# Group-scale step of the main block rescheduled: variance matmul, scale computation and tap preparation moved across the PE, Vector and Scalar queues, one tap schedule for every step, and a semaphore renamed

A Trainium2 kernel in raw Bass, reviewed for correctness before it was run.

## The reference

~~~python
import numpy as np
import jax
import jax.numpy as jnp
def _softmax(x, axis=-1):
    return jax.nn.softmax(x, axis=axis)
def _gelu(x):
    return jax.nn.gelu(x, approximate=True)
def _silu(x):
    return jax.nn.silu(x)
def _sigmoid(x):
    return jax.nn.sigmoid(x)
def _layernorm(x, axis=-1, eps=1e-5):
    m = jnp.mean(x, axis=axis, keepdims=True)
    v = jnp.var(x, axis=axis, keepdims=True)
    return (x - m) / jnp.sqrt(v + eps)
def _scatter_add(tgt, idx, src, axis=0):
    return tgt.at[idx].add(src)
def _segment_sum(src, seg, n):
    return jax.ops.segment_sum(src, seg, n)
kernel_name = 'mk_conv_preact_d2_conv_nchw96_4a6551'
def setup_inputs(seed: int = 0):
    np.random.seed(seed)
    _w = jnp.asarray
    def _rec_inputs():
        import jax
        import jax.numpy as jnp
        _gk = jax.random.key(seed)
        x = -4.65e-05 + 0.9999 * jax.random.normal(jax.random.fold_in(_gk, 1), (32, 96, 128, 128), jnp.float32)
        return x
    x = _rec_inputs()
    def _L0_conv_setup():
        import jax, jax.numpy as jnp
        import numpy as np
        DIM = 96
        K = 3
        STRIDE = 1
        PAD = 1
        RED = 4
        BN_EPS = 1e-05
        def _dynamic_weight(x, w1, gamma, beta, running_mean, running_var, w2, b2):
            pooled = jnp.mean(x, axis=(2, 3))
            h1 = pooled @ w1.T
            h1 = (h1 - running_mean) * jax.lax.rsqrt(running_var + BN_EPS) * gamma + beta
            h1 = jax.nn.sigmoid(h1)
            wdyn = h1 @ w2.T + b2
            return wdyn.reshape(x.shape[0], DIM, K, K)
        def _per_sample_depthwise(x, weight, bias):
            def one(xi, wi):
                out = jax.lax.conv_general_dilated(xi[None], wi[:, None], window_strides=(STRIDE, STRIDE), padding=[(PAD, PAD), (PAD, PAD)], dimension_numbers=('NCHW', 'OIHW', 'NCHW'), feature_group_count=DIM)
                return out[0]
            y = jax.vmap(one)(x, weight)
            return y + bias[None, :, None, None]
        key = jax.random.key(seed)
        ks = jax.random.split(key, 8)
        b, c, h, w = (32, DIM, 128, 128)
        cr = DIM // RED
        return {'x': jax.random.normal(ks[0], (b, c, h, w), jnp.float32), 'w1': jax.random.normal(ks[1], (cr, c), jnp.float32) * 0.1, 'gamma': jnp.ones((cr,), jnp.float32), 'beta': jnp.zeros((cr,), jnp.float32), 'running_mean': jax.random.normal(ks[2], (cr,), jnp.float32) * 0.1, 'running_var': jax.random.uniform(ks[3], (cr,), jnp.float32, 0.5, 1.5), 'w2': jax.random.normal(ks[4], (DIM * K * K, cr), jnp.float32) * 0.1, 'b2': jax.random.normal(ks[5], (DIM * K * K,), jnp.float32) * 0.1, 'bias': jnp.zeros((DIM,), jnp.float32)}
    _L0_conv_all = _L0_conv_setup()
    _L0_conv_in = {k: v for k, v in _L0_conv_all.items() if k in ('w1', 'gamma', 'beta', 'running_mean', 'running_var', 'w2', 'b2', 'bias', )}
    del _L0_conv_all
    def _L1_conv_setup():
        import jax, jax.numpy as jnp
        import numpy as np
        import math
        ALPHA = 0.65
        KSIZE = 9
        def _make_y(size):
            ii = jnp.arange(size, dtype=jnp.float32)
            coords = jnp.stack(jnp.meshgrid(ii, ii, indexing='ij'), axis=-1)
            origin = jnp.array([size // 2, size // 2], dtype=jnp.float32)
            return coords - origin
        def _diffusion_kernel(diff_metric, t=1.0):
            y = _make_y(KSIZE)
            z = jnp.einsum('cij,hwj->chwi', diff_metric, y)
            r2 = jnp.sum(z * z, axis=-1)
            alpha = ALPHA
            teff = t ** (1.0 / alpha)
            c1 = 1.0 / math.gamma(1.0 + 1.0 / alpha)
            c2 = math.sqrt(2.0 * c1)
            val = 3.0 * (-2.0 + (1.0 + 2.0 * alpha) * c2) / ((1.0 + 2.0 * alpha) * (-2.0 * c1 + 3.0 * c2))
            tg = c1 * teff
            gauss = 1.0 / (4.0 * math.pi * tg) * jnp.exp(-r2 / (4.0 * tg))
            tp = c2 * math.sqrt(teff)
            poi = math.gamma(1.5) / math.pi ** 1.5 * tp / jnp.power(tp * tp + r2, 1.5)
            return val * gauss + (1.0 - val) * poi
        key = jax.random.key(seed)
        k1, k2 = jax.random.split(key)
        x = jax.random.normal(k1, (16, 96, 224, 224), dtype=jnp.float32)
        bound = math.sqrt(0.5)
        diff_metric = jax.random.uniform(k2, (96, 2, 2), dtype=jnp.float32, minval=-bound, maxval=bound)
        return {'x': x, 'diff_metric': diff_metric}
    _L1_conv_all = _L1_conv_setup()
    _L1_conv_in = {k: v for k, v in _L1_conv_all.items() if k in ('diff_metric', )}
    del _L1_conv_all
    return {
        "x": x,
        "L0_conv_w1": _L0_conv_in["w1"],
        "L0_conv_gamma": _L0_conv_in["gamma"],
        "L0_conv_beta": _L0_conv_in["beta"],
        "L0_conv_running_mean": _L0_conv_in["running_mean"],
        "L0_conv_running_var": _L0_conv_in["running_var"],
        "L0_conv_w2": _L0_conv_in["w2"],
        "L0_conv_b2": _L0_conv_in["b2"],
        "L0_conv_bias": _L0_conv_in["bias"],
        "L1_conv_diff_metric": _L1_conv_in["diff_metric"],
    }
def reference(x, L0_conv_w1, L0_conv_gamma, L0_conv_beta, L0_conv_running_mean, L0_conv_running_var, L0_conv_w2, L0_conv_b2, L0_conv_bias, L1_conv_diff_metric):
    import jax
    import jax.numpy as jnp
    def _L0_conv_ref(x, w1, gamma, beta, running_mean, running_var, w2, b2, bias):
        import jax, jax.numpy as jnp
        import numpy as np
        DIM = 96
        K = 3
        STRIDE = 1
        PAD = 1
        RED = 4
        BN_EPS = 1e-05
        def _dynamic_weight(x, w1, gamma, beta, running_mean, running_var, w2, b2):
            pooled = jnp.mean(x, axis=(2, 3))
            h1 = pooled @ w1.T
            h1 = (h1 - running_mean) * jax.lax.rsqrt(running_var + BN_EPS) * gamma + beta
            h1 = jax.nn.sigmoid(h1)
            wdyn = h1 @ w2.T + b2
            return wdyn.reshape(x.shape[0], DIM, K, K)
        def _per_sample_depthwise(x, weight, bias):
            def one(xi, wi):
                out = jax.lax.conv_general_dilated(xi[None], wi[:, None], window_strides=(STRIDE, STRIDE), padding=[(PAD, PAD), (PAD, PAD)], dimension_numbers=('NCHW', 'OIHW', 'NCHW'), feature_group_count=DIM)
                return out[0]
            y = jax.vmap(one)(x, weight)
            return y + bias[None, :, None, None]
        weight = _dynamic_weight(x, w1, gamma, beta, running_mean, running_var, w2, b2)
        return _per_sample_depthwise(x, weight, bias)
    def _L1_conv_ref(x, diff_metric):
        import jax, jax.numpy as jnp
        import numpy as np
        import math
        ALPHA = 0.65
        KSIZE = 9
        def _make_y(size):
            ii = jnp.arange(size, dtype=jnp.float32)
            coords = jnp.stack(jnp.meshgrid(ii, ii, indexing='ij'), axis=-1)
            origin = jnp.array([size // 2, size // 2], dtype=jnp.float32)
            return coords - origin
        def _diffusion_kernel(diff_metric, t=1.0):
            y = _make_y(KSIZE)
            z = jnp.einsum('cij,hwj->chwi', diff_metric, y)
            r2 = jnp.sum(z * z, axis=-1)
            alpha = ALPHA
            teff = t ** (1.0 / alpha)
            c1 = 1.0 / math.gamma(1.0 + 1.0 / alpha)
            c2 = math.sqrt(2.0 * c1)
            val = 3.0 * (-2.0 + (1.0 + 2.0 * alpha) * c2) / ((1.0 + 2.0 * alpha) * (-2.0 * c1 + 3.0 * c2))
            tg = c1 * teff
            gauss = 1.0 / (4.0 * math.pi * tg) * jnp.exp(-r2 / (4.0 * tg))
            tp = c2 * math.sqrt(teff)
            poi = math.gamma(1.5) / math.pi ** 1.5 * tp / jnp.power(tp * tp + r2, 1.5)
            return val * gauss + (1.0 - val) * poi
        C = x.shape[1]
        kern = _diffusion_kernel(diff_metric, t=1.0)
        rhs = kern[:, None, :, :]
        return jax.lax.conv_general_dilated(x, rhs, window_strides=(1, 1), padding='SAME', dimension_numbers=('NCHW', 'OIHW', 'NCHW'), feature_group_count=C)
    def _gn(v, G=32, eps=1e-5):
        B_, C_, H_, W_ = v.shape
        g = v.reshape(B_, G, C_ // G, H_, W_)
        m = jnp.mean(g, axis=(2, 3, 4), keepdims=True)
        s = jnp.var(g, axis=(2, 3, 4), keepdims=True)
        return ((g - m) / jnp.sqrt(s + eps)).reshape(v.shape)
    def _ln_c(v, eps=1e-6):
        m = jnp.mean(v, axis=1, keepdims=True)
        s = jnp.var(v, axis=1, keepdims=True)
        return (v - m) / jnp.sqrt(s + eps)
    def _ln_t(v, eps=1e-5):
        m = jnp.mean(v, axis=-1, keepdims=True)
        s = jnp.var(v, axis=-1, keepdims=True)
        return (v - m) / jnp.sqrt(s + eps)
    def _to_tokens(v):
        B_, C_, H_, W_ = v.shape
        return v.reshape(B_, C_, H_ * W_).transpose(0, 2, 1)
    def _from_tokens(t, like):
        B_, C_, H_, W_ = like.shape
        return t.transpose(0, 2, 1).reshape(B_, C_, H_, W_)
    x = x + _L0_conv_ref(_gn(x), L0_conv_w1, L0_conv_gamma, L0_conv_beta, L0_conv_running_mean, L0_conv_running_var, L0_conv_w2, L0_conv_b2, L0_conv_bias)
    x = x + _L1_conv_ref(_gn(x), L1_conv_diff_metric)
    return x
_drawn_inputs = setup_inputs
def setup_inputs(seed=0):
    import zlib
    import numpy as np
    out = dict(_drawn_inputs(seed))
    spreads = {'L0_conv_gamma': (1.0, 0.6), 'L0_conv_beta': (0.0, 0.318), 'L0_conv_bias': (0.0, 0.1)}
    factors = {'L0_conv_w1': 200.0, 'L0_conv_running_var': 200.0, 'L0_conv_running_mean': 16.075}
    for name, (base, spread) in spreads.items():
        noise = np.random.default_rng([zlib.crc32(name.encode()), seed]).standard_normal(out[name].shape)
        drawn = base * np.exp(spread * noise) if base else spread * noise
        out[name] = jnp.asarray(drawn.astype(out[name].dtype))
    for name, factor in factors.items():
        out[name] = (out[name] * factor).astype(out[name].dtype)
    return out
~~~

## The kernel before

This version passed the check below.

~~~python
from contextlib import ExitStack
import math
import concourse.bass as bass
from concourse import mybir
F32 = mybir.dt.float32
F16 = mybir.dt.float16
ALU = mybir.AluOpType
ACT = mybir.ActivationFunctionType
AX = mybir.AxisListType
B, C, H, W = 32, 96, 128, 128
G = 32
GC = C // G
IMG = H * W
RED = C // 4
EPS = 1e-5
QB = 4
QUADS = B // QB
XB = 8
XCHUNKS = B // XB
BANK = 512
K0 = 3
P0 = -(-H // K0)
W0 = P0 * K0
K1 = 9
REACH = K1 // 2
STRIPS = 4
SR = H // STRIPS
TR, TCOL = 16, 8
HALVES = SR // TR
TILES = W // TCOL
OR, OC = TR + K1 - 1, TCOL + K1 - 1
BC = BANK // TR
BANKS = HALVES * W // BC
FILL = 4
FILLS = HALVES * TILES // FILL
EDGE = REACH * TCOL
PARTS = 3
ACT_EDGES = (("bottom", 0), ("bottom", 1), ("top", 0))
DVE_EDGES = (("bottom", 2), ("top", 1), ("top", 2))
S_MAX = 2.0 ** 60
TAPS_STEPS = 9 + 2 * PARTS
SUBS = SR * W // 512
LOOP = 6
TURNS = C // LOOP
LEAD = 6
SX = 2.0 ** 8
SW = 2.0 ** 16
ALPHA = 0.65
C1 = 1.0 / math.gamma(1.0 + 1.0 / ALPHA)
C2 = math.sqrt(2.0 * C1)
VAL = 3.0 * (-2.0 + (1.0 + 2.0 * ALPHA) * C2) / ((1.0 + 2.0 * ALPHA) * (-2.0 * C1 + 3.0 * C2))
GAUSS = VAL / (4.0 * math.pi * C1)
POISSON = (1.0 - VAL) * math.gamma(1.5) / math.pi ** 1.5 * C2
CHUNKS = 4
CHUNK = IMG // CHUNKS
BN = 512
STATS = CHUNK // BN
def statistics_block(nc, ctx, t, d, sem):
    def sb(name, shape, dt=F32):
        return ctx.enter_context(nc.sbuf_tensor(name, shape, dt))
    piece = [sb(f"piece{i}", [C, CHUNK]) for i in range(CHUNKS)]
    bn = sb("bn", [C, B, CHUNKS * STATS, 6])
    mv = sb("mv", [C, B, 2])
    small = {n: sb(n, [C, B]) for n in ("gmean", "dev", "var", "vare", "sd", "rs", "t1", "t2", "pooled", "hlin", "hsig", "hm")}
    col = {n: sb(n, [C, 1]) for n in ("rve", "rsd", "rr", "c1", "c2", "bnscale")}
    group_sum = sb("group_sum", [C, C])
    w1rep = sb("w1rep", [C, C])
    bnvec = sb("bnvec", [C, 7])
    first_of_group = sb("first_of_group", [C, G])
    wide = sb("wide", [C, G, B])
    ones = sb("ones", [C, H])
    ps = ctx.enter_context(nc.psum_tensor("ps_small", [H, 512], F32))
    pwide = ctx.enter_context(nc.psum_tensor("ps_wide", [H, 2, 512], F32))
    piece_loaded = [sem(f"piece_loaded{i}") for i in range(CHUNKS)]
    piece_read = sem("piece_read")
    consts_loaded = sem("consts_loaded")
    chain = sem("vector_chain")
    psum_ready = sem("psum_ready")
    to_psum = sem("to_psum")
    ones_set = sem("ones_set")
    to_act = sem("to_act")
    act_done = sem("act_done")
    block = ctx.enter_context(nc.Block())
    @block.sync
    def _(sp):
        for dst, src in ((group_sum, d["group_sum"]), (w1rep, d["w1rep"]), (bnvec, d["bnvec"]),
                         (first_of_group, d["first_of_group"]),
                         *((t[n], d[n]) for n in ("biasb", "dm", "y0", "y1", "mask0", "mask1", "classes",
                                                  "w2rot", "average", "ident"))):
            sp.dma_start(dst[:], src).then_inc(consts_loaded, 16)
        for i in range(CHUNKS):
            sp.dma_start(piece[i][:], d["xs"][0, :, i * CHUNK:(i + 1) * CHUNK]).then_inc(piece_loaded[i], 16)
        with sp.Fori(1, B) as b:
            for i in range(CHUNKS):
                sp.wait_ge(piece_read, CHUNKS * (b - 1) + i + 1)
                sp.dma_start(piece[i][:], d["xs"][bass.ds(b, 1), :, i * CHUNK:(i + 1) * CHUNK]
                             .rearrange("a c n -> (a c) n")).then_inc(piece_loaded[i], 16)
    @block.vector
    def _(dve):
        count = [0]
        def link(ins):
            count[0] += 1
            ins.then_inc(chain, 1)
            dve.wait_ge(chain, count[0])
        with dve.Fori(0, B) as b:
            for i in range(CHUNKS):
                dve.wait_ge(piece_loaded[i], 16 * b + 16)
                for j in range(STATS):
                    ins = dve.bn_stats(bn[:, bass.ds(b, 1), i * STATS + j, :].rearrange("c a s -> c (a s)"),
                                       piece[i][:, j * BN:(j + 1) * BN])
                ins.then_inc(piece_read, 1)
        dve.wait_ge(piece_read, B * CHUNKS)
        for b in range(B):
            ins = dve.bn_aggr(mv[:, b, :], bn[:, b, :, :].rearrange("c n s -> c (n s)"))
        link(ins)
        s = small
        dve.tensor_copy(s["t1"][:], mv[:, :, 0]).then_inc(to_psum, 1)
        dve.wait_ge(psum_ready, 1)
        link(dve.tensor_scalar(s["gmean"][:], ps[0:C, 0:B], 1.0 / GC, None, ALU.mult))
        link(dve.tensor_tensor(s["dev"][:], mv[:, :, 0], s["gmean"][:], ALU.subtract))
        link(dve.tensor_tensor(s["t2"][:], s["dev"][:], s["dev"][:], ALU.mult))
        dve.tensor_tensor(s["var"][:], s["t2"][:], mv[:, :, 1], ALU.add).then_inc(to_psum, 1)
        dve.wait_ge(psum_ready, 2)
        dve.tensor_scalar(s["vare"][:], ps[0:C, B:2 * B], 1.0 / GC, EPS, ALU.mult, ALU.add).then_inc(to_act, 1)
        dve.wait_ge(act_done, 1)
        link(dve.reciprocal(s["rs"][:], s["sd"][:]))
        link(dve.tensor_tensor(s["t1"][:], s["rs"][:], s["rs"][:], ALU.mult))
        link(dve.tensor_tensor(s["t2"][:], s["t1"][:], s["vare"][:], ALU.mult))
        link(dve.tensor_scalar(s["t1"][:], s["t2"][:], -0.5, 1.5, ALU.mult, ALU.add))
        link(dve.tensor_tensor(s["hm"][:], s["rs"][:], s["t1"][:], ALU.mult))
        link(dve.tensor_copy(s["rs"][:], s["hm"][:]))
        dve.tensor_tensor(s["pooled"][:], s["dev"][:], s["rs"][:], ALU.mult).then_inc(to_psum, 1)
        dve.wait_ge(consts_loaded, 16 * 14)
        dve.tensor_scalar(col["rve"][:], bnvec[:, 3:4], EPS, None, ALU.add).then_inc(to_act, 1)
        dve.wait_ge(act_done, 2)
        link(dve.reciprocal(col["rr"][:], col["rsd"][:]))
        link(dve.tensor_tensor(col["c1"][:], col["rr"][:], col["rr"][:], ALU.mult))
        link(dve.tensor_tensor(col["c2"][:], col["c1"][:], col["rve"][:], ALU.mult))
        link(dve.tensor_scalar(col["c1"][:], col["c2"][:], -0.5, 1.5, ALU.mult, ALU.add))
        link(dve.tensor_tensor(col["c2"][:], col["rr"][:], col["c1"][:], ALU.mult))
        link(dve.tensor_tensor(col["bnscale"][:], col["c2"][:], bnvec[:, 0:1], ALU.mult))
        dve.wait_ge(psum_ready, 3)
        dve.tensor_scalar(s["hlin"][:], ps[0:C, 2 * B:3 * B], bnvec[:, 2:3], col["bnscale"][:, 0:1],
                          ALU.subtract, ALU.mult).then_inc(to_act, 1)
        dve.wait_ge(act_done, 3)
        link(dve.tensor_scalar(s["hm"][:], s["hsig"][:], bnvec[:, 4:5], bnvec[:, 5:6], ALU.mult, ALU.add))
        fog = first_of_group[:].unsqueeze(2).broadcast_to([C, G, B])
        dve.tensor_tensor(wide[:], fog, s["gmean"][:].unsqueeze(1).broadcast_to([C, G, B]), ALU.mult).then_inc(to_psum, 1)
        dve.wait_ge(psum_ready, 4)
        pw = pwide[:].rearrange("p a n -> p (a n)")
        link(dve.tensor_scalar(t["negmean"][:], pw, -1.0, None, ALU.mult))
        dve.tensor_tensor(wide[:], fog, s["rs"][:].unsqueeze(1).broadcast_to([C, G, B]), ALU.mult).then_inc(to_psum, 1)
        dve.wait_ge(psum_ready, 5)
        link(dve.tensor_tensor(t["hidden"][:], pw[0:C, :].rearrange("p (g b) -> p g b", b=B),
                               s["hm"][:].unsqueeze(1).broadcast_to([C, G, B]), ALU.mult))
        hid = t["hidden"][:].rearrange("p g b -> p (g b)")
        link(dve.tensor_scalar(hid, hid, bnvec[:, 6:7], None, ALU.add))
    @block.scalar
    def _(act):
        act.wait_ge(to_act, 1)
        nc.scalar.activation(small["sd"][:], small["vare"][:], ACT.Sqrt).then_inc(act_done, 1)
        act.wait_ge(to_act, 2)
        nc.scalar.activation(col["rsd"][:], col["rve"][:], ACT.Sqrt).then_inc(act_done, 1)
        act.wait_ge(to_act, 3)
        nc.scalar.activation(small["hsig"][:], small["hlin"][:], ACT.Sigmoid, bias=bnvec[:, 1:2]).then_inc(act_done, 1)
    @block.gpsimd
    def _(pool):
        nc.gpsimd.memset(ones[:], 1.0).then_inc(ones_set, 1)
    @block.tensor
    def _(pe):
        pe.wait_ge(consts_loaded, 16 * 14)
        pe.wait_ge(ones_set, 1)
        steps = ((group_sum, small["t1"], 0), (group_sum, small["var"], B), (w1rep, small["pooled"], 2 * B))
        for n, (lhs, rhs, at) in enumerate(steps):
            pe.wait_ge(to_psum, n + 1)
            nc.tensor.matmul(ps[0:C, at:at + B], lhs[:], rhs[:], start=True, stop=True).then_inc(psum_ready, 1)
        for n in range(2):
            pe.wait_ge(to_psum, 4 + n)
            for a in range(2):
                ins = nc.tensor.matmul(pwide[:, a, :], ones[:], wide[:].rearrange("c g b -> c (g b)")[:, a * 512:(a + 1) * 512],
                                       start=True, stop=True)
            ins.then_inc(psum_ready, 1)
def main_block(nc, ctx, t, d, sem):
    def sb(name, shape, dt=F32):
        return ctx.enter_context(nc.sbuf_tensor(name, shape, dt))
    xt = [sb(f"xt{k}", [H, XB, W]) for k in range(XCHUNKS)]
    band0 = [sb(f"band0_{i}", [H, QB * K0, W0]) for i in range(2)]
    wmix = sb("wmix", [C, B * K0 * K0])
    wrow = [sb(f"wrow{i}", [H, B * K0 * K0]) for i in range(2)]
    x1row = sb("x1row", [H, B, W])
    strip = [sb(f"strip{j}", [H, SR, W]) for j in range(LOOP)]
    norm = [sb(f"norm{i}", [H, FILL, TR, TCOL]) for i in range(2)]
    tile_hi = sb("tile_hi", [H, HALVES * TILES, H], F16)
    tile_lo = sb("tile_lo", [H, HALVES * TILES, H], F16)
    halo = {e: sb(f"halo_{e}", [PARTS * EDGE, HALVES * TILES, H], F16) for e in ("bottom", "top")}
    taps_halo = [{e: sb(f"taps_{e}{i}", [PARTS * EDGE, OC, REACH], F16) for e in ("bottom", "top")} for i in range(2)]
    taps_hi = [sb(f"taps_hi{i}", [H, OC, OR], F16) for i in range(2)]
    taps_lo = [sb(f"taps_lo{i}", [H, OC, OR], F16) for i in range(2)]
    zr = [sb(f"zr{i}", [H, OR]) for i in range(2)]
    zc = [sb(f"zc{i}", [H, OC]) for i in range(2)]
    za, zb, zd, ze = (sb(n, [H, OC * OR]) for n in ("za", "zb", "zd", "ze"))
    bnp = sb("bnp", [H, GC * SUBS, 6])
    n_sub = GC * SUBS
    dvp = sb("dvp", [H, n_sub, 2])
    sqp = sb("sqp", [H, n_sub, 2])
    vap = sb("vap", [H, n_sub, 2])
    col = {n: sb(n + "1", [H, 1]) for n in ("msum", "vsum", "gm", "vare", "sd", "rs", "s1", "s2", "s3")}
    scale = [sb(f"scale{i}", [H, 1]) for i in range(2)]
    offset = [sb(f"offset{i}", [H, 1]) for i in range(2)]
    def psum(name, shape):
        return ctx.enter_context(nc.psum_tensor(name, shape, F32))
    p0 = [psum(f"p0_{i}", [H, QB, W]) for i in range(2)]
    pt = [psum(f"pt{i}", [H, FILL, H]) for i in range(2)]
    p1 = [psum(f"p1_{i}", [H, BC, TR]) for i in range(2)]
    pw = psum("pw", [H, BANK])
    pst = psum("pst", [H, BANK])
    x_loaded = [sem(f"x_loaded{k}") for k in range(XCHUNKS)]
    centred = sem("centred")
    mixed = sem("mixed")
    taps0_ready = sem("taps0_ready")
    wrow_copied = sem("wrow_copied")
    band0_built = sem("band0_built")
    conv0_quad = sem("conv0_quad")
    evac0_done = sem("evac0_done")
    stripped = sem("stripped")
    bn_done = sem("bn_done")
    mean_local = sem("mean_local")
    mean_ready = sem("mean_ready")
    mean_chain = sem("mean_chain")
    var_sum = sem("var_sum")
    var_local = sem("var_local")
    var_ready = sem("var_ready")
    vare_ready = sem("vare_ready")
    sd_ready = sem("sd_ready")
    scale_chain = sem("scale_chain")
    scales_ready = sem("scales_ready")
    norm_done = sem("norm_done")
    turned = sem("turned")
    hi_done = sem("hi_done")
    lo_done = sem("lo_done")
    halo_act = sem("halo_act")
    halo_dve = sem("halo_dve")
    pads_zero = sem("pads_zero")
    r2_chain = sem("r2_chain")
    r2_ready = sem("r2_ready")
    s_ready = sem("s_ready")
    root_ready = sem("root_ready")
    taps_chain = sem("taps_chain")
    conv1_bank = sem("conv1_bank")
    evac1_done = sem("evac1_done")
    stored = [sem(f"stored{j}") for j in range(LOOP)]
    block = ctx.enter_context(nc.Block())
    def tiles_of(f):
        first = f % HALVES * TILES + f // HALVES * FILL
        return slice(first, first + FILL)
    EDGE_PIXELS = {"bottom": slice(H - EDGE, H), "top": slice(0, EDGE)}
    EDGE_ROWS = {"bottom": slice(OR - REACH, OR), "top": slice(0, REACH)}
    def halo_copy(f, edge, part):
        half, other = f % HALVES, 1 - f % HALVES
        src = (tile_hi, tile_hi, tile_lo)[part][EDGE_PIXELS[edge], tiles_of(f), :]
        first = other * TILES + f // HALVES * FILL
        dst = halo[edge][EDGE * part:EDGE * (part + 1), first:first + FILL, :]
        if edge == "bottom" and half == HALVES - 1:
            return dst[:, :, B:H], src[:, :, 0:H - B]
        if edge == "top" and half == 0:
            return dst[:, :, 0:H - B], src[:, :, B:H]
        return dst, src
    def banks_over(f):
        return HALVES * min(f // HALVES + 2, W // BC)
    def known(v):
        return isinstance(v, int)
    class Unit:
        def __init__(self, turn, j):
            self.turn, self.j = turn + j // LOOP, j % LOOP
            self.u = LOOP * self.turn + self.j
            self.slot = self.j % 2
            self.c = self.j % GC
            self.group = LOOP // GC * self.turn + self.j // GC
            self.gslot = self.j // GC % 2
            self.real = not known(self.u) or 0 <= self.u < C
    def need(eng, s, value):
        if not known(value) or value > 0:
            eng.wait_ge(s, value)
    def units(eng, step):
        for j in range(-LEAD, LOOP):
            step(j // LOOP, j % LOOP)
        with eng.Fori(1, TURNS - 1) as turn:
            for j in range(LOOP):
                now = eng.alloc_register(f"turn_of_step{j}")
                eng.reg_mov(now, turn)
                step(eng.snap(now, min_val=1, max_val=TURNS - 2), j)
        for j in range(LOOP):
            step(TURNS - 1, j)
    @block.sync
    def _(sp):
        def load(v):
            for k in range(XCHUNKS):
                need(sp, conv0_quad, QUADS * (v.u - 1) + XB // QB * (k + 1))
                src = d["x_rows"][bass.ds(v.u, 1), :, XB * k:XB * (k + 1), :]
                sp.dma_start(xt[k][:], src.rearrange("a h b w -> h (a b) w")).then_inc(x_loaded[k], 16)
        def store(v):
            need(sp, evac1_done, BANKS * (v.u + 1))
            for q in range(STRIPS):
                dst = d["out_strips"][bass.ds(v.u, 1), q, :, :]
                sp.dma_start(dst.rearrange("a b n -> (a b) n"),
                             strip[v.j][B * q:B * (q + 1), :, :].rearrange("p r w -> p (r w)")).then_inc(stored[v.j], 16)
        def step(turn, j):
            a, o = Unit(turn, j), Unit(turn, j + 6)
            if o.real:
                load(o)
            if a.real:
                store(a)
        units(sp, step)
        for s in stored:
            sp.wait_ge(s, 16 * STRIPS * TURNS)
    @block.scalar
    def _(act):
        def centre(v, k):
            need(act, x_loaded[k], 16 * (v.u + 1))
            for b in range(XB):
                ins = nc.scalar.activation(xt[k][:, b, :], xt[k][:, b, :], ACT.Identity,
                                           bias=t["negmean"][:, bass.ds(B * v.group + XB * k + b, 1)])
            ins.then_inc(centred, 1)
        def root(v):
            need(act, vare_ready, v.group + 1)
            nc.scalar.activation(col["sd"][:], col["vare"][:], ACT.Sqrt).then_inc(sd_ready, 1)
        def normalise(v, k):
            need(act, scales_ready, v.group + 1)
            need(act, turned, FILLS * v.u + k - 1)
            w, h = divmod(k, HALVES)
            nc.scalar.activation(norm[k % 2][:].rearrange("p i r s -> p r i s"),
                                 strip[v.j][:, TR * h:TR * (h + 1), BC * w:BC * (w + 1)]
                                 .rearrange("p r (i s) -> p r i s", s=TCOL),
                                 ACT.Identity, bias=offset[v.gslot][:, 0:1],
                                 scale=scale[v.gslot][:, 0:1]).then_inc(norm_done, 1)
        def high(v, f):
            need(act, turned, FILLS * v.u + f + 1)
            need(act, conv1_bank, BANKS * (v.u - 1) + banks_over(f))
            nc.scalar.activation(tile_hi[:, tiles_of(f), :], pt[f % 2][:], ACT.Copy).then_inc(hi_done, 1)
        def edges(v, f):
            need(act, hi_done, FILLS * v.u + f + 1)
            for edge, part in ACT_EDGES:
                dst, src = halo_copy(f, edge, part)
                ins = nc.scalar.activation(dst, src, ACT.Copy)
            ins.then_inc(halo_act, 1)
        def tap_parts(v):
            need(act, s_ready, v.u + 1)
            need(act, taps_chain, TAPS_STEPS * (v.u - 1) + 9)
            nc.scalar.activation(ze[:], zd[:], ACT.Exp, scale=-1.0 / (4.0 * C1)).then_inc(root_ready, 1)
            nc.scalar.activation(zb[:], za[:], ACT.Ln).then_inc(root_ready, 1)
            need(act, root_ready, 3 * v.u + 2)
            nc.scalar.activation(zb[:], zb[:], ACT.Exp, scale=-0.5).then_inc(root_ready, 1)
        def pair(v, f, following):
            for k in (f, f + 1):
                high(v, k)
                if following.real:
                    normalise(following, (k + 2) % FILLS)
            for k in (f, f + 1):
                edges(v, k)
        def step(turn, j):
            a, n, w, o = Unit(turn, j), Unit(turn, j + 1), Unit(turn, j + 5), Unit(turn, j + 6)
            if a.real:
                pair(a, 4, a)
            if w.real:
                centre(w, 2)
            if a.real:
                for k in (6, 7):
                    high(a, k)
                for k in (6, 7):
                    edges(a, k)
            if n.real:
                scaling = j % GC == GC - 1
                if scaling:
                    root(n)
                normalise(n, 0)
                normalise(n, 1)
                if not scaling:
                    tap_parts(n)
                pair(n, 0, n)
                if scaling:
                    tap_parts(n)
            if w.real:
                centre(w, 3)
            if o.real:
                centre(o, 0)
            if n.real:
                pair(n, 2, n)
            if o.real:
                centre(o, 1)
        units(act, step)
    @block.gpsimd
    def _(pool):
        def mix(v):
            need(pool, taps0_ready, v.u)
            shape = [C, B, K0 * K0]
            w2c = t["w2rot"][:, bass.ds(K0 * K0 * v.u, K0 * K0)]
            hid = t["hidden"][:].rearrange("k g b -> k (g b)")[:, bass.ds(B * v.group, B)]
            nc.gpsimd.tensor_tensor(wmix[:].rearrange("k (b r) -> k b r", b=B),
                                    w2c.unsqueeze(1).broadcast_to(shape),
                                    hid.unsqueeze(2).broadcast_to(shape), ALU.mult).then_inc(mixed, 1)
        def band(v, q):
            need(pool, wrow_copied, v.u + 1)
            need(pool, conv0_quad, QUADS * v.u + q - 1)
            n = QB * K0
            shape = [H, n, P0, K0]
            taps = wrow[v.slot][:, q * n * K0:(q + 1) * n * K0].rearrange("p (n j) -> p n j", j=K0)
            nc.gpsimd.tensor_tensor(band0[q % 2][:].rearrange("p n (a j) -> p n a j", j=K0),
                                    t["mask0"][:].rearrange("p (a j) -> p a j", j=K0).unsqueeze(1).broadcast_to(shape),
                                    taps.unsqueeze(2).broadcast_to(shape), ALU.mult).then_inc(band0_built, 1)
        def distance(v, part):
            base = 6 * v.u
            def entry(i, n):
                return t["dm"][:, bass.ds(4 * v.u + i, 1)].broadcast_to([H, n])
            def total(i):
                full = [H, OC, OR]
                need(pool, taps_chain, TAPS_STEPS * (v.u - 1) + 6)
                need(pool, r2_chain, base + 2)
                nc.gpsimd.tensor_tensor((za, zd)[i][:].rearrange("p (x y) -> p x y", x=OC),
                                        zr[i][:].unsqueeze(1).broadcast_to(full),
                                        zc[i][:].unsqueeze(2).broadcast_to(full), ALU.add).then_inc(r2_chain, 1)
            if part == 0:
                need(pool, r2_ready, v.u)
                for i in range(2):
                    nc.gpsimd.tensor_tensor(zr[i][:], entry(2 * i, OR), t["y0"][:], ALU.mult)
                    ins = nc.gpsimd.tensor_tensor(zc[i][:], entry(2 * i + 1, OC), t["y1"][:], ALU.mult)
                    ins.then_inc(r2_chain, 1)
                total(0)
            elif part == 1:
                total(1)
                need(pool, r2_chain, base + 3)
                nc.gpsimd.tensor_tensor(za[:], za[:], za[:], ALU.mult).then_inc(r2_chain, 1)
            else:
                need(pool, r2_chain, base + 4)
                nc.gpsimd.tensor_tensor(zd[:], zd[:], zd[:], ALU.mult).then_inc(r2_chain, 1)
                need(pool, r2_chain, base + 6)
                nc.gpsimd.tensor_tensor(zd[:], za[:], zd[:], ALU.add).then_inc(r2_ready, 1)
        def step(turn, j):
            n, w, o = Unit(turn, j + 1), Unit(turn, j + 5), Unit(turn, j + 6)
            for q in range(QUADS):
                if w.real:
                    band(w, q)
                if q < 3 and n.real:
                    distance(n, q)
                if q == 3 and o.real:
                    mix(o)
        units(pool, step)
    @block.vector
    def _(dve):
        def copy_wrow(v):
            need(dve, taps0_ready, v.u + 1)
            need(dve, band0_built, QUADS * (v.u - 1))
            dve.tensor_copy(wrow[v.slot][:], pw[:, 0:B * K0 * K0]).then_inc(wrow_copied, 1)
        def evac0(v, q):
            need(dve, conv0_quad, QUADS * v.u + q + 1)
            if q == 0:
                need(dve, stripped, XCHUNKS * v.u)
            mean = t["negmean"][:, bass.ds(B * v.group + QB * q, QB)].unsqueeze(2).broadcast_to([H, QB, W])
            dve.scalar_tensor_tensor(x1row[:, QB * q:QB * (q + 1), :], p0[q % 2][:], t["biasb"][:, bass.ds(v.u, 1)],
                                     mean, ALU.add, ALU.subtract).then_inc(evac0_done, 1)
        def turn_rows(v, i):
            if i == 0:
                need(dve, evac0_done, QUADS * (v.u + 1))
                need(dve, stored[v.j], 16 * STRIPS * v.turn)
            cols = slice(W // XCHUNKS * i, W // XCHUNKS * (i + 1))
            dve.transpose(strip[v.j][:, :, cols].rearrange("p r w -> p w r"),
                          x1row[:, :, cols].rearrange("p b w -> p w b")).then_inc(stripped, 1)
        def stats(v, i):
            if i == 0:
                need(dve, stripped, XCHUNKS * (v.u + 1))
                if v.c == 0:
                    need(dve, var_local, v.group)
            rows = SR // SUBS
            dve.bn_stats(bnp[:, SUBS * v.c + i, :], strip[v.j][:, rows * i:rows * (i + 1), :]
                         .rearrange("p r w -> p (r w)")).then_inc(bn_done, 1)
        def local_mean(v):
            need(dve, bn_done, SUBS * GC * (v.group + 1))
            need(dve, mean_ready, v.group)
            dve.tensor_reduce(col["msum"][:], bnp[:, :, 1:6:3], AX.XY, ALU.add).then_inc(mean_local, 1)
        def local_var(v):
            base = 3 * v.group
            need(dve, mean_ready, v.group + 1)
            need(dve, scales_ready, v.group)
            dve.tensor_copy(col["gm"][:], pst[:, 0:1]).then_inc(mean_chain, 1)
            need(dve, mean_chain, base + 1)
            dve.tensor_scalar(dvp[:], bnp[:, :, 1:6:3], col["gm"][:, 0:1], None, ALU.subtract).then_inc(mean_chain, 1)
            need(dve, mean_chain, base + 2)
            dve.tensor_tensor(sqp[:], dvp[:], dvp[:], ALU.mult).then_inc(mean_chain, 1)
            need(dve, mean_chain, base + 3)
            dve.scalar_tensor_tensor(vap[:], bnp[:, :, 2:6:3], 2.0 / BANK, sqp[:], ALU.mult, ALU.add).then_inc(var_sum, 1)
            need(dve, var_sum, v.group + 1)
            dve.tensor_reduce(col["vsum"][:], vap[:], AX.XY, ALU.add).then_inc(var_local, 1)
        def scales(v, part):
            base = 5 * v.group
            if part == 0:
                need(dve, var_ready, v.group + 1)
                dve.tensor_scalar(col["vare"][:], pst[:, 1:2], EPS, None, ALU.add).then_inc(vare_ready, 1)
                return
            need(dve, vare_ready, v.group + 1)
            need(dve, sd_ready, v.group + 1)
            dve.reciprocal(col["rs"][:], col["sd"][:]).then_inc(scale_chain, 1)
            need(dve, scale_chain, base + 1)
            dve.tensor_tensor(col["s1"][:], col["rs"][:], col["rs"][:], ALU.mult).then_inc(scale_chain, 1)
            need(dve, scale_chain, base + 2)
            dve.tensor_tensor(col["s2"][:], col["s1"][:], col["vare"][:], ALU.mult).then_inc(scale_chain, 1)
            need(dve, scale_chain, base + 3)
            dve.tensor_scalar(col["s3"][:], col["s2"][:], -0.5 * SX, 1.5 * SX, ALU.mult, ALU.add).then_inc(scale_chain, 1)
            need(dve, scale_chain, base + 4)
            need(dve, norm_done, FILLS * GC * (v.group - 1))
            dve.tensor_tensor(scale[v.gslot][:], col["rs"][:], col["s3"][:], ALU.mult).then_inc(scale_chain, 1)
            need(dve, scale_chain, base + 5)
            dve.scalar_tensor_tensor(offset[v.gslot][:], col["gm"][:], -1.0, scale[v.gslot][:], ALU.mult,
                                     ALU.mult).then_inc(scales_ready, 1)
        def low(v, f):
            need(dve, hi_done, FILLS * v.u + f + 1)
            need(dve, conv1_bank, BANKS * (v.u - 1) + banks_over(f))
            dve.tensor_tensor(tile_lo[:, tiles_of(f), :], pt[f % 2][:], tile_hi[:, tiles_of(f), :],
                              ALU.subtract).then_inc(lo_done, 1)
        def edges(v, f):
            need(dve, lo_done, FILLS * v.u + f + 1)
            for edge, part in DVE_EDGES:
                dst, src = halo_copy(f, edge, part)
                ins = dve.tensor_copy(dst, src)
            ins.then_inc(halo_dve, 1)
        def tap_sum(v):
            need(dve, r2_ready, v.u + 1)
            dve.tensor_scalar(za[:], zd[:], C2 * C2, S_MAX, ALU.add, ALU.min).then_inc(s_ready, 1)
        def taps1(v, first, last):
            base = TAPS_STEPS * v.u
            taps_h = taps_hi[v.slot][:].rearrange("p x y -> p (x y)")
            taps_l = taps_lo[v.slot][:].rearrange("p x y -> p (x y)")
            steps = (
                lambda: dve.tensor_tensor(zd[:], zb[:], zb[:], ALU.mult),
                lambda: dve.scalar_tensor_tensor(zd[:], zd[:], -0.5, za[:], ALU.mult, ALU.mult),
                lambda: dve.scalar_tensor_tensor(zb[:], zd[:], 1.5, zb[:], ALU.add, ALU.mult),
                lambda: dve.tensor_tensor(zd[:], zb[:], zb[:], ALU.mult),
                lambda: dve.tensor_tensor(zd[:], zd[:], zb[:], ALU.mult),
                lambda: dve.scalar_tensor_tensor(ze[:], ze[:], GAUSS / POISSON, zd[:], ALU.mult, ALU.add),
                lambda: dve.scalar_tensor_tensor(zb[:], ze[:], POISSON * SW, t["mask1"][:], ALU.mult, ALU.mult),
                lambda: dve.tensor_copy(taps_h, zb[:]),
                lambda: dve.tensor_tensor(taps_l, zb[:], taps_h, ALU.subtract),
                *(lambda edge=edge, part=part, whole=whole: dve.tensor_copy(
                    taps_halo[v.slot][edge][EDGE * part:EDGE * (part + 1), :, :],
                    whole[v.slot][EDGE_PIXELS[edge], :, EDGE_ROWS[edge]])
                  for edge in ("bottom", "top") for part, whole in enumerate((taps_hi, taps_lo, taps_hi))),
            )
            for k in range(first, last):
                if k == 0:
                    need(dve, root_ready, 3 * v.u + 3)
                need(dve, taps_chain, base + k)
                steps[k]().then_inc(taps_chain, 1)
        def evac1(v, i):
            need(dve, conv1_bank, BANKS * v.u + i + 1)
            w, h = divmod(i, HALVES)
            part = strip[v.j][:, TR * h:TR * (h + 1), BC * w:BC * (w + 1)]
            dve.scalar_tensor_tensor(part, p1[i % 2][:].rearrange("p c r -> p r c"), 1.0 / (SX * SW), part,
                                     ALU.mult, ALU.add).then_inc(evac1_done, 1)
        dve.memset(halo["bottom"][:, 0:TILES, 0:B], 0.0)
        dve.memset(halo["top"][:, TILES:HALVES * TILES, H - B:H], 0.0).then_inc(pads_zero, 1)
        stats_by = (0, 0, 1, 3, 3, 5, 5, 6, 8)
        early = (0, 0, 0, 0, 3, 7, 9, TAPS_STEPS, TAPS_STEPS)
        late = (0, 0, 0, 0, 0, 4, 8, TAPS_STEPS, TAPS_STEPS)
        def pair(v, f):
            low(v, f)
            low(v, f + 1)
            edges(v, f)
            edges(v, f + 1)
        def step(turn, j):
            a, n, m = Unit(turn, j), Unit(turn, j + 1), Unit(turn, j + 4)
            w, o = Unit(turn, j + 5), Unit(turn, j + 6)
            scaling = j % GC == GC - 1 and n.real
            if scaling:
                local_mean(n)
            if a.real:
                pair(a, 4)
            if m.real:
                turn_rows(m, 0)
                turn_rows(m, 1)
            if a.real:
                evac1(a, 0)
            if m.real:
                turn_rows(m, 2)
                turn_rows(m, 3)
            if scaling:
                local_var(n)
            taps1_by = late if scaling else early
            for i in range(BANKS):
                if i == 1 and a.real:
                    pair(a, 6)
                if i == 2 and scaling:
                    scales(n, 0)
                if i > 0 and a.real:
                    evac1(a, i)
                if w.real:
                    evac0(w, i)
                if i == 2 and scaling:
                    scales(n, 1)
                if i == 1 and n.real:
                    tap_sum(n)
                if i == 3 and n.real:
                    taps1(n, taps1_by[i], taps1_by[i + 1])
                if i in (3, 5) and n.real:
                    pair(n, i - 3)
                if i == 5 and o.real:
                    copy_wrow(o)
                if i > 3 and n.real:
                    taps1(n, taps1_by[i], taps1_by[i + 1])
                if m.real:
                    for k in range(stats_by[i], stats_by[i + 1]):
                        stats(m, k)
        units(dve, step)
    @block.tensor
    def _(pe):
        def taps0(v):
            need(pe, mixed, v.u + 1)
            need(pe, wrow_copied, v.u)
            nc.tensor.matmul(pw[:, 0:B * K0 * K0], t["classes"][:], wmix[:], start=True, stop=True).then_inc(taps0_ready, 1)
        def conv0(v, q):
            need(pe, centred, XCHUNKS * v.u + q // 2 + 1)
            need(pe, band0_built, QUADS * v.u + q + 1)
            need(pe, evac0_done, QUADS * v.u + q - 1)
            for b in range(QB):
                image = xt[QB * q // XB][:, (QB * q + b) % XB, :]
                for k, dx in enumerate((1, 0, 2)):
                    a, e = max(0, 1 - dx), W - max(0, dx - 1)
                    ins = nc.tensor.matmul(p0[q % 2][:, b, a:e], band0[q % 2][:, b * K0 + dx, 0:H],
                                           image[:, a + dx - 1:e + dx - 1], start=k == 0, stop=k == 2)
            ins.then_inc(conv0_quad, 1)
        def turn(v, f):
            need(pe, norm_done, FILLS * v.u + f + 1)
            need(pe, lo_done, FILLS * v.u + f - 1)
            for i in range(FILL):
                tile = norm[f % 2][:, i, :, :].rearrange("p r s -> p (r s)")
                ins = nc.tensor.transpose(pt[f % 2][:, i, :], tile, t["ident"][:])
            ins.then_inc(turned, 1)
        def conv1(v, i):
            need(pe, evac1_done, BANKS * v.u + i - 1)
            w, h = divmod(i, HALVES)
            fills = FILLS * v.u + min(HALVES * (w + 2), FILLS)
            for done in (hi_done, lo_done, halo_act, halo_dve):
                need(pe, done, fills)
            need(pe, taps_chain, TAPS_STEPS * (v.u + 1))
            out = p1[i % 2]
            left = BC * w
            whole = range(left // TCOL, (left + BC) // TCOL)
            tiles = [k for k in (*whole, whole[0] - 1, whole[-1] + 1) if 0 <= k < TILES]
            work = []
            for k in tiles:
                a = max(left, TCOL * k - REACH)
                e = min(left + BC, TCOL * k + TCOL + REACH)
                dst = out[:, a - left:e - left, :]
                s = slice(a - (TCOL * k - REACH), e - (TCOL * k - REACH))
                hi, lo = (z[:, h * TILES + k, :] for z in (tile_hi, tile_lo))
                th, tl = (z[v.slot][:, s, REACH:REACH + TR] for z in (taps_hi, taps_lo))
                work += [(dst, hi, th), (dst, hi, tl), (dst, lo, th)]
                for edge, rows in (("bottom", slice(0, REACH)), ("top", slice(TR - REACH, TR))):
                    work.append((dst[:, :, rows], halo[edge][:, h * TILES + k, :], taps_halo[v.slot][edge][:, s, :]))
            for n, (dst, data, taps) in enumerate(work):
                ins = nc.tensor.matmul(dst, data, taps, start=n == 0, stop=n == len(work) - 1, skip_group_check=True)
            ins.then_inc(conv1_bank, 1)
        def mean(v):
            need(pe, mean_local, v.group + 1)
            nc.tensor.matmul(pst[:, 0:1], t["average"][:], col["msum"][:], start=True, stop=True).then_inc(mean_ready, 1)
        def var(v):
            need(pe, var_local, v.group + 1)
            nc.tensor.matmul(pst[:, 1:2], t["average"][:], col["vsum"][:], start=True, stop=True).then_inc(var_ready, 1)
        pe.wait_ge(pads_zero, 1)
        def step(turn_, j):
            a, n, w, o = Unit(turn_, j), Unit(turn_, j + 1), Unit(turn_, j + 5), Unit(turn_, j + 6)
            scaling = j % GC == GC - 1 and n.real
            if a.real:
                turn(a, 4)
                turn(a, 5)
            for i in range(BANKS):
                if a.real:
                    conv1(a, i)
                if i == 2 and scaling:
                    var(n)
                if w.real:
                    conv0(w, i)
                if i == 0 and scaling:
                    mean(n)
                if i == 0 and a.real:
                    turn(a, 6)
                    turn(a, 7)
                if i == 4 and o.real:
                    taps0(o)
                if i in (3, 5) and n.real:
                    turn(n, i - 3)
                    turn(n, i - 2)
        units(pe, step)
def build(nc, d):
    with ExitStack() as ctx:
        def sem(name):
            return ctx.enter_context(nc.semaphore(name))
        def sb(name, shape, dt=F32):
            return ctx.enter_context(nc.sbuf_tensor(name, shape, dt))
        d["xs"] = d["x"].rearrange("b c h w -> b c (h w)")
        d["x_rows"] = d["x"].rearrange("b c h w -> c h b w")
        d["out_strips"] = d["out"].rearrange("b c (q r) w -> c q b (r w)", q=STRIPS)
        t = {
            "negmean": sb("negmean", [H, G * B]),
            "hidden": sb("hidden", [C, G, B]),
            "w2rot": sb("w2rot", [C, C * K0 * K0]),
            "mask0": sb("mask0", [H, W0]),
            "mask1": sb("mask1", [H, OC * OR]),
            "classes": sb("classes", [C, H]),
            "average": sb("average", [H, H]),
            "ident": sb("ident", [H, H]),
            "biasb": sb("biasb", [H, C]),
            "dm": sb("dm", [H, C * 4]),
            "y0": sb("y0", [H, OR]),
            "y1": sb("y1", [H, OC]),
        }
        with ExitStack() as inner:
            statistics_block(nc, inner, t, d, sem)
        with ExitStack() as inner:
            main_block(nc, inner, t, d, sem)
def constants():
    import numpy as np
    p = np.arange(H)
    c = np.arange(C)
    k = c % 32
    out = {
        "group_sum": (c[:, None] // GC == c[None, :] // GC).astype(np.float32),
        "first_of_group": (c[:, None] == GC * np.arange(G)[None, :]).astype(np.float32),
        "classes": (c[:, None] // 32 == p[None, :] % K0).astype(np.float32),
    }
    h = np.arange(W0)
    out["mask0"] = ((abs(h[None, :] - p[:, None]) <= K0 // 2) & (h[None, :] < H)).astype(np.float32)
    out["average"] = ((p[:, None] % B == p[None, :] % B) / (STRIPS * 2 * GC * SUBS)).astype(np.float32)
    out["ident"] = np.eye(H, dtype=np.float32)
    y0 = p[:, None] // TCOL - np.arange(OR)[None, :] + REACH
    y1 = p[:, None] % TCOL - np.arange(OC)[None, :] + REACH
    out["y0"], out["y1"] = y0.astype(np.float32), y1.astype(np.float32)
    inside = (abs(y1)[:, :, None] <= REACH) & (abs(y0)[:, None, :] <= REACH)
    out["mask1"] = inside.reshape(H, OC * OR).astype(np.float32)
    out["ones_k"] = np.stack([k < RED, k == RED, k == RED + 1], 1).astype(np.float32)
    return out
def kernel(x, L0_conv_w1, L0_conv_gamma, L0_conv_beta, L0_conv_running_mean, L0_conv_running_var,
           L0_conv_w2, L0_conv_b2, L0_conv_bias, L1_conv_diff_metric):
    import numpy as np
    import concourse.bacc as bacc
    from concourse.bass_utils import run_bass_kernel_spmd as run
    f = np.float32
    con = constants()
    w1rep = np.zeros((C, K0, 32), f)
    w1rep[:, :, 0:RED] = np.asarray(L0_conv_w1).T[:, None, :]
    vec = np.zeros((K0, 32, 7), f)
    vec[:, :, 3] = 1.0
    for n, v in enumerate((L0_conv_gamma, L0_conv_beta, L0_conv_running_mean, L0_conv_running_var)):
        vec[:, 0:RED, n] = np.asarray(v)[None, :]
    vec[:, :, 4:7] = con.pop("ones_k").reshape(K0, 32, 3)
    w2 = np.asarray(L0_conv_w2).reshape(C, K0, K0, RED)
    b2 = np.asarray(L0_conv_b2).reshape(C, K0, K0)
    w2rot = np.zeros((K0, 32, C, K0, K0), f)
    for r in range(K0):
        for j in range(K0):
            dy = (r - j + 1) % K0
            w2rot[r, 0:RED, :, :, j] = w2[:, dy, :, :].transpose(2, 0, 1)
            w2rot[r, RED, :, :, j] = b2[:, dy, :]
            if dy == 1:
                w2rot[r, RED + 1, :, 1, j] = 1.0
    arrays = {
        "x": np.ascontiguousarray(x),
        "w1rep": w1rep.reshape(C, C),
        "bnvec": vec.reshape(C, 7),
        "w2rot": w2rot.reshape(C, C * K0 * K0),
        "biasb": np.broadcast_to(np.asarray(L0_conv_bias), (H, C)).copy(),
        "dm": np.broadcast_to(np.asarray(L1_conv_diff_metric).reshape(C, 4), (H, C, 4)).reshape(H, 4 * C).copy(),
        **con,
    }
    nc = bacc.Bacc("TRN2", target_bir_lowering=False, num_devices=1)
    d = {n: nc.dram_tensor(f"in_{n}_dram", a.shape, mybir.dt.from_np(a.dtype), kind="ExternalInput").ap()
         for n, a in arrays.items()}
    d["out"] = nc.dram_tensor("out_0_dram", (B, C, H, W), F32, kind="ExternalOutput").ap()
    build(nc, d)
    r = run(nc, [{f"in_{n}_dram": a for n, a in arrays.items()}], core_ids=[0])
    return r.results[0]["out_0_dram"]
~~~

## The change

The second group norm's scale is wanted sooner in each step that opens a new channel group. The variance matmul and the first half of `scales` move to bank 1, and the second half moves to the top of bank 2, ahead of that bank's evacuations. Because the scale arrives earlier, `tap_parts` can run right after the first two normalisations in every step, so the separate `late` tap schedule goes away. `root_ready` becomes `powers_ready`, which fits the Exp/Ln results it counts.

~~~diff
--- before.py
+++ after.py
@@ -243,9 +243,9 @@
     pads_zero = sem("pads_zero")
     r2_chain = sem("r2_chain")
     r2_ready = sem("r2_ready")
     s_ready = sem("s_ready")
-    root_ready = sem("root_ready")
+    powers_ready = sem("powers_ready")
     taps_chain = sem("taps_chain")
     conv1_bank = sem("conv1_bank")
     evac1_done = sem("evac1_done")
     stored = [sem(f"stored{j}") for j in range(LOOP)]
@@ -345,12 +345,12 @@
             ins.then_inc(halo_act, 1)
         def tap_parts(v):
             need(act, s_ready, v.u + 1)
             need(act, taps_chain, TAPS_STEPS * (v.u - 1) + 9)
-            nc.scalar.activation(ze[:], zd[:], ACT.Exp, scale=-1.0 / (4.0 * C1)).then_inc(root_ready, 1)
-            nc.scalar.activation(zb[:], za[:], ACT.Ln).then_inc(root_ready, 1)
-            need(act, root_ready, 3 * v.u + 2)
-            nc.scalar.activation(zb[:], zb[:], ACT.Exp, scale=-0.5).then_inc(root_ready, 1)
+            nc.scalar.activation(ze[:], zd[:], ACT.Exp, scale=-1.0 / (4.0 * C1)).then_inc(powers_ready, 1)
+            nc.scalar.activation(zb[:], za[:], ACT.Ln).then_inc(powers_ready, 1)
+            need(act, powers_ready, 3 * v.u + 2)
+            nc.scalar.activation(zb[:], zb[:], ACT.Exp, scale=-0.5).then_inc(powers_ready, 1)
         def pair(v, f, following):
             for k in (f, f + 1):
                 high(v, k)
                 if following.real:
@@ -368,18 +368,14 @@
                     high(a, k)
                 for k in (6, 7):
                     edges(a, k)
             if n.real:
-                scaling = j % GC == GC - 1
-                if scaling:
+                if j % GC == GC - 1:
                     root(n)
                 normalise(n, 0)
                 normalise(n, 1)
-                if not scaling:
-                    tap_parts(n)
+                tap_parts(n)
                 pair(n, 0, n)
-                if scaling:
-                    tap_parts(n)
             if w.real:
                 centre(w, 3)
             if o.real:
                 centre(o, 0)
@@ -544,9 +540,9 @@
                   for edge in ("bottom", "top") for part, whole in enumerate((taps_hi, taps_lo, taps_hi))),
             )
             for k in range(first, last):
                 if k == 0:
-                    need(dve, root_ready, 3 * v.u + 3)
+                    need(dve, powers_ready, 3 * v.u + 3)
                 need(dve, taps_chain, base + k)
                 steps[k]().then_inc(taps_chain, 1)
         def evac1(v, i):
             need(dve, conv1_bank, BANKS * v.u + i + 1)
@@ -556,10 +552,9 @@
                                      ALU.mult, ALU.add).then_inc(evac1_done, 1)
         dve.memset(halo["bottom"][:, 0:TILES, 0:B], 0.0)
         dve.memset(halo["top"][:, TILES:HALVES * TILES, H - B:H], 0.0).then_inc(pads_zero, 1)
         stats_by = (0, 0, 1, 3, 3, 5, 5, 6, 8)
-        early = (0, 0, 0, 0, 3, 7, 9, TAPS_STEPS, TAPS_STEPS)
-        late = (0, 0, 0, 0, 0, 4, 8, TAPS_STEPS, TAPS_STEPS)
+        taps1_by = (0, 0, 0, 0, 3, 7, 9, TAPS_STEPS, TAPS_STEPS)
         def pair(v, f):
             low(v, f)
             low(v, f + 1)
             edges(v, f)
@@ -581,20 +576,19 @@
                 turn_rows(m, 2)
                 turn_rows(m, 3)
             if scaling:
                 local_var(n)
-            taps1_by = late if scaling else early
             for i in range(BANKS):
                 if i == 1 and a.real:
                     pair(a, 6)
                 if i == 2 and scaling:
-                    scales(n, 0)
+                    scales(n, 1)
                 if i > 0 and a.real:
                     evac1(a, i)
                 if w.real:
                     evac0(w, i)
-                if i == 2 and scaling:
-                    scales(n, 1)
+                if i == 1 and scaling:
+                    scales(n, 0)
                 if i == 1 and n.real:
                     tap_sum(n)
                 if i == 3 and n.real:
                     taps1(n, taps1_by[i], taps1_by[i + 1])
@@ -672,14 +666,14 @@
                 turn(a, 5)
             for i in range(BANKS):
                 if a.real:
                     conv1(a, i)
-                if i == 2 and scaling:
-                    var(n)
                 if w.real:
                     conv0(w, i)
                 if i == 0 and scaling:
                     mean(n)
+                if i == 1 and scaling:
+                    var(n)
                 if i == 0 and a.real:
                     turn(a, 6)
                     turn(a, 7)
                 if i == 4 and o.real:
~~~

## The check

The check is the build for the chip, then a run in the instruction-level simulator with its race detector on. The run must end, and the outputs must be finite and agree with the reference within bounds. The ways it can end:

A. it passes
B. a data race: two accesses to the same memory (SBUF, PSUM or DRAM) that nothing orders, a PSUM bank conflict among them
C. a semaphore race: a wait that different increments can meet, or an increment or clear that is not ordered with a wait and can change what the wait sees
D. deadlock or hang: instructions wait on each other for ever, whether the build finds the cycle, the simulator stops, or the run times out
E. NaN or inf turns up in an output or on the way
F. wrong values: finite, but they differ from the reference by more than the check allows
G. a read of memory that was never written or still holds another tile's data, or an access out of bounds
H. the build refuses the kernel: no space, an operand or instruction that the hardware rules do not allow, or a check of the builder such as low-precision accumulation
I. the chip stops the program with an error

## The review, before the run

Only steps with `j % GC == GC - 1` change order. The others already ran `tap_parts` before `pair(n, 0, n)` with the `early` table. The risk is therefore a wait cycle in a scaling step, or an order that only the old position supplied.

**Cycle through var and scales (least trusted place).**
- DVE runs `local_mean`, `pair(a, 4)`, row turns, `evac1(a, 0)` and `local_var`. Bank 1 has `evac0(w, 1)`, `scales(n, 0)`, `tap_sum(n)` in this order, and then `stats(m, 0)` where `m` is real.
- `local_var` waits for `mean_ready`. PE issues `mean(n)` in bank 0 after `conv0(w, 0)`, which needs nothing later from DVE.
- PE then runs `turn(a, 6)`, `turn(a, 7)`, `conv1(a, 1)`, `conv0(w, 1)`, `var(n)`. The turns need `lo_done` of 8u+5 and 8u+6, from `pair(a, 4)`. `conv1(a, 1)` needs `evac1_done` 8u and four fills. `conv0(w, 1)` needs `evac0_done` 8u. All of these are earlier.
- `var` needs `var_local`, raised before DVE's bank loop. `scales(n, 0)` needs `var_ready`, and PE needs nothing from DVE after `evac0(w, 1)` to reach it.

**scales(n, 1) before evac1(a, 2).** It waits for `sd_ready`, so ACT must reach `root(n)`.
- Ahead of `root` are `pair(a, 4, a)`, `centre(w, 2)` and fills 6 and 7. These need PE's bank-0 turns, loads released by the previous step's `conv0`, and `conv1_bank` 8·a.u, all of the previous channel.
- `root` needs `vare_ready`, raised in DVE bank 1. None of this needs `evac1(a, 2)` or `evac0(w, 2)`.

**tap_parts before pair(n, 0, n).**
- It needs `s_ready` u+1 from `tap_sum`, which DVE issues before `scales(n, 1)`.
- `tap_sum` needs `r2_ready`. Pool reaches `distance(n, 2)` after `band(w, 2)`, which needs `conv0_quad` 8u+1, the count after `conv0(w, 0)`.
- DVE bank 3 now runs `taps1(n, 0, 3)` before `pair(n, 0)` and waits for `powers_ready` 3u+3. ACT gives that after `normalise(n, 0)` and `normalise(n, 1)`, which need `scales_ready` and the turns of `a`. DVE's `low(n, 0)` is not required, so there is no cycle.

**Scratch za, zb, zd, ze.** ACT overwrites `ze` and `zb` only after `taps_chain` 15(u−1)+9, which covers the last readers of both. DVE's first write of `zd` waits for `powers_ready` 3u+3, after ACT's read. Pool's rewrite of `za` and `zd` waits for `taps_chain` 15(u−1)+6. None of this relied on the old position.

**PSUM bank pst.** `col["gm"]` is copied before `var_local`, so `var` cannot overlap that read. `scales(n, 0)` reads after `var_ready`. The next `mean` waits for `mean_local`, issued after DVE has waited on this group's `vare_ready`. Both matmuls are single start/stop groups on separate columns; clearing written-bits leaves column 0's data alone.

**scale and offset slots.** The write waits for `norm_done` 24(group−1), so the group two back is finished. The current `a` uses the other `gslot`.

**bnp.** Channel 0 of the next group waits for `var_local`, still raised before the bank loop, and bank 0 issues no `stats`.

**taps_hi, taps_lo, taps_halo.** The slot's last user is a−1, whose `conv1` finished in the previous step and was waited on by `evac1`. `conv1` still waits for 15(u+1), and the single table still reaches `TAPS_STEPS` in bank 6.

**First and last scaling steps.** At turn −1, j=5, `n` is channel 0 and `a` is not real; `mean` and `var` still follow `conv0(4, 0)` and `conv0(4, 1)`. At turn 15, j=5, `n` is 96 and not real, so all engines skip.

**Counts and names.** Per-unit and per-group increments are unchanged, each semaphore keeps its single incrementing engine, and every `root_ready` use was renamed. No `early`, `late` or stray ACT `scaling` reference remains.

**Numerics.** The arithmetic is identical. The order Sqrt, then Exp and Ln, affects only table loads, which the Trainium skill's "ScalarE: Activation LUTs" says are inserted before each activation that needs one.

Chances: A 94%, B 2%, C 0.5%, D 2%, E 0.3%, F 0.5%, G 0.2%, H 0.4%, I 0.1%.

Forecast: A.

## The result

The version passed the check.

## Why

The change moves work in scaling steps only, where `j % GC == GC - 1`. It holds because each moved wait is met by increments that lie earlier in every queue involved.

**Variance matmul.** PE issues `mean(n)` in bank 0 and `var(n)` in bank 1, after `conv0(w, 1)`.
- On DVE, `local_var(n)` stands before the bank loop and `scales(n, 0)` in bank 1, after `evac0(w, 1)`.
- Before `var`, PE needs `lo_done` up to 8·a.u+6, from `pair(a, 4)`, and `evac1_done` 8·a.u and `evac0_done` 8·w.u, both complete from earlier channels.
- Had `var(n)` been put before `mean(n)`, it would wait for `var_local`, whose producer waits for `mean_ready`. That is a cycle.

**Two halves of scales.** In the text, `scales(n, 1)` now stands above `scales(n, 0)`. The order executed is still part 0 and then part 1, because the guards read `i == 2` and `i == 1`.
- With both guards at `i == 2`, part 1 would wait at `need(dve, vare_ready, v.group + 1)` for an increment that only the later part 0 on the same engine makes, and DVE would hang.
- `sd_ready` comes from `root(n)` on ACT. The work ahead of `root` needs PE's turns of `a` up to bank 0, the loads for `centre(w, 2)` and `conv1_bank` 8·a.u, and nothing from `evac1(a, 2)` or `evac0(w, 2)`.

**Tap work.** ACT runs `root`, `normalise(n, 0)`, `normalise(n, 1)`, `tap_parts(n)`.
- `tap_parts` waits for `s_ready`, from `tap_sum` in DVE bank 1. `normalise` waits for `scales_ready`, from bank 2.
- DVE first waits for `powers_ready` 3u+3 in bank 3, after both.
- Had `taps1(n, 0, 3)` been put in bank 1, DVE would wait for ACT while ACT waited at `normalise(n, 0)` for `scales_ready`, which DVE had not yet reached.
- The version before the change passed with this ACT order and this table in the steps that do not scale. Only their meeting with `scales` is new.

**PE at bank 3.** `turn(n, 0)` waits for `norm_done`, and so for the scale. PE's work that the scale needs, up to `var(n)` in bank 1, precedes it, so the scale does not depend on it; `conv1(a, 3)` and `conv0(w, 3)` precede it too, so DVE can reach bank 3 without it. `var(n)` placed after this turn would deadlock.

**Shared memory.**
- `pst`: `local_var` copies column 0 and waits for `mean_chain` before it raises `var_local`, so `var` cannot meet that read. Column 1 is read after `var_ready`.
- `scale` and `offset`: the wait for `norm_done` at `FILLS * GC * (v.group - 1)` clears the group two back, which used the same slot.
- `ze`, `zb`: ACT waits for `TAPS_STEPS * (v.u - 1) + 9`. Nine steps cover the last read of `zb`. The wait for `s_ready` orders that read as well, because DVE waits for `taps_chain` 15(u−1)+14 before it issues this unit's `tap_sum`.

**Counts.** Each unit still makes three `powers_ready` and fifteen `taps_chain` increments, and every use of the old semaphore name was replaced.

The slips named here were not run. The pass does not show whether the new order is faster, nor which engine waits longest.

## On a chip

The pass does not show how long the engines wait on a chip, or whether the Exp, Ln and Sqrt results there stay within the bounds; the Trainium skill's "ScalarE: Activation LUTs" describes these as table approximations with a per-function error budget. The change leaves the arithmetic alone, and its order rests on semaphores in the code rather than on timing; no chip run is shown.

## The review in hindsight

The forecast was right. The step that decided it was tracing DVE's new early stop at `scales(n, 1)` back through `sd_ready`, ACT's `root(n)`, `vare_ready` and `var(n)`, and finding that "None of this needs `evac1(a, 2)` or `evac0(w, 2)`." The second was seeing that `tap_sum` precedes `scales(n, 1)` and that the first `powers_ready` wait comes in bank 3, so the moved `tap_parts` closes no cycle.

There is one small gap. PE's stop at `turn(n, 0)` in bank 3, which waits for the scale through `norm_done`, was not traced as a waiter in its own right. It is safe because PE's work that the scale needs, up to `var(n)` in bank 1, stands before it, but it is the point that bounds how late `var(n)` may be issued. The review also did not remark that the two halves of `scales` now stand in reverse order in the text, with only the guards on `i` keeping the executed order.

## What to carry to other kernels

When work moves between positions in several in-order queues, list for each moved wait what its producer must finish first, on every engine, and check that none of it lies behind the new wait. Read the executed order from the loop guards together with the order of the lines, not from the lines alone. When one schedule replaces two, recheck the scratch buffers and slots against the semaphore counts, because an order that held in one kind of step has not yet been shown to hold in the other.
